# State-space layer, routed mixture of experts, then attention with feed-forward layer

A Trainium2 kernel in raw Bass, and a series of changes to it. Each change is traced through the code, then its result is given.

The kernel runs in phases over 4096 tokens: normalisation and gate scores, routing to slots, a state-space recurrence with shared experts, the routed experts, a weighted combine, and attention with a feed-forward layer. In `routed_experts`, `SLOT_BLOCKS` is 4096 * 6 / 128 + 64 = 256 blocks of 128 slots, worked in 64 rounds of `RING` = 4. For each block Pool gathers token rows into `xr[j]` and weights into `w[j]`, the tensor engine transposes and multiplies, the vector engine copies `tr` to `xT[j]` and forms `hid[j]`, the scalar engine applies `Silu` and copies `yp` to `yo[j]`, and the sync engine stores `yo[j]` to `slot_out`. SBUF buffers exist once per `j`, while the PSUM buffers `tr`, `gu` and `yp` exist twice and are shared by blocks `j` and `j + 2`. Every engine runs its own instruction stream, and explicit semaphores, one per stage and per `j`, order them by counts that grow with the round `i`.

## The inputs

The reference program's inputs, by name, type and shape:

~~~text
L0_attn_u: float32 [4, 1024, 256]
L0_attn_log_neg_real: float32 [64]
L0_attn_imag: float32 [64]
L0_attn_B_mat: float32 [64, 256]
L0_attn_C_mat: float32 [256, 64]
L0_attn_D: float32 [256]
L0_attn_gamma: float32 [256]
L0_attn_beta: float32 [256]
L0_ffn_gate_w: float32 [64, 256]
L0_ffn_gate_bias: float32 [64]
L0_ffn_eg_w: float32 [64, 128, 256]
L0_ffn_eu_w: float32 [64, 128, 256]
L0_ffn_ed_w: float32 [64, 256, 128]
L0_ffn_sg_w: float32 [256, 256]
L0_ffn_su_w: float32 [256, 256]
L0_ffn_sd_w: float32 [256, 256]
L1_attn_Wq: float32 [256, 1024]
L1_attn_bq: float32 [1024]
L1_attn_Wk: float32 [256, 1024]
L1_attn_bk: float32 [1024]
L1_attn_Wv: float32 [256, 1024]
L1_attn_bv: float32 [1024]
L1_attn_Wo: float32 [1024, 256]
L1_attn_bo: float32 [256]
L1_ffn_w_gate: int32 [768, 256]
L1_ffn_w_up: int32 [768, 256]
L1_ffn_w_down: int32 [256, 768]
~~~

## The kernel

This version passes the check below. Parts that the changes do not touch are left out, as marked.

~~~python
from contextlib import ExitStack
import concourse.bass as bass
from concourse import mybir
ALU = mybir.AluOpType
ACT = mybir.ActivationFunctionType
AX = mybir.AxisListType
F32 = mybir.dt.float32
I32 = mybir.dt.int32
P = 128
BATCH, SEQ, D = 4, 1024, 256
T = BATCH * SEQ
NT = T // P
DC = D // P
NS = 64
E, GROUPS, TOPG, TOPK = 64, 8, 4, 6
EG = E // GROUPS
INTER = 128
NSH = 2
SLOT_BLOCKS = T * TOPK // P + E
SLOTS = SLOT_BLOCKS * P
H, C = 16, 64
HC = H * C
HID = 768
HT = HID // P
QS = C + 2
EPS = 1e-5
LOG_SEQ = 10
TWO_PI_HI, TWO_PI_MID, TWO_PI_LO = 6.28125, 0.0019350051879882812, 3.019916050561733e-07
ROUND_MAGIC = 12582912.0
INV_TWO_PI = 0.15915494309189535
def view(ap, dims, offset=0):
    return bass.AP(tensor=ap.tensor, offset=ap.offset + offset, ap=[list(ap.ap[0])] + [list(d) for d in dims])
def wait(eng, sem, value):
    if isinstance(value, int) and value <= 0:
        return
    eng.wait_ge(sem, value)
def settle(eng, sem):
    eng.sem_inc(sem, 1)
class Chain:
    def __init__(self, eng, sem):
        self.eng, self.sem, self.n = eng, sem, 0
    def __call__(self, ins):
# ... lines 43 to 47 left out
    def join(self):
        self.eng.wait_ge(self.sem, self.n)
class Alloc:
    def __init__(self, nc, ctx, tag):
        self.nc, self.ctx, self.tag = nc, ctx, tag
    def sb(self, name, shape, dt=F32):
        return self.ctx.enter_context(self.nc.sbuf_tensor(f"{self.tag}_{name}", shape, dt))
    def ps(self, name, shape=(P, 512), dt=F32):
        return self.ctx.enter_context(self.nc.psum_tensor(f"{self.tag}_{name}", list(shape), dt))
    def sem(self, name):
        return self.ctx.enter_context(self.nc.semaphore(f"{self.tag}_{name}"))
def tokens(ap):
    return ap.rearrange("(n p) d -> p n d", p=P)
# ... lines 61 to 72 left out
        def _(pool):
            c = Chain(pool, s)
            c.mark(nc.gpsimd.memset(k.ident[:], 0.0))
            c.mark(nc.gpsimd.memset(k.upper[:], 1.0))
            c.mark(nc.gpsimd.memset(k.ones[:], 1.0))
            c.mark(nc.gpsimd.memset(k.tri8[:], 1.0))
            c.mark(nc.gpsimd.memset(k.top_half[:], 1.0))
            c.mark(nc.gpsimd.memset(k.minus_half[:], -0.5))
            c.join()
            c.mark(nc.gpsimd.affine_select(out=k.ident[:], in_=k.ident[:], compare_op=ALU.not_equal, fill=1.0,
                                           base=0, pattern=[[-1, P]], channel_multiplier=1))
            c.mark(nc.gpsimd.affine_select(out=k.upper[:], in_=k.upper[:], compare_op=ALU.is_gt, fill=0.0,
                                           base=0, pattern=[[1, P]], channel_multiplier=-1))
            c.mark(nc.gpsimd.affine_select(out=k.tri8[:], in_=k.tri8[:], compare_op=ALU.is_gt, fill=0.0,
                                           base=0, pattern=[[1, GROUPS], [-1, GROUPS]], channel_multiplier=0))
            c.mark(nc.gpsimd.affine_select(out=k.top_half[:], in_=k.top_half[:], compare_op=ALU.is_gt, fill=0.0,
                                           base=NS, pattern=[[0, 1]], channel_multiplier=-1))
            c.mark(nc.gpsimd.iota(k.iota_p[:], [[P, 2]], base=0, channel_multiplier=1,
                                  allow_small_or_imprecise_dtypes=True))
            c.mark(nc.gpsimd.iota(k.tokid[:], [[P, NT]], base=0, channel_multiplier=1,
                                  allow_small_or_imprecise_dtypes=True))
            c.join()
def normalise_and_score(nc, k, io, scratch):
    with ExitStack() as ctx:
# ... lines 97 to 108 left out
        PER = NT // 4
        with nc.Block() as block:
            @block.sync
            def _(sp):
                for q in range(4):
                    sp.dma_start(k.x[:, q * PER:(q + 1) * PER, :],
                                 tokens(io["u"])[:, q * PER:(q + 1) * PER, :]).then_inc(x_in[q], 16)
                sp.dma_start(gate_wT[:], io["gate_wT"].rearrange("(c p) e -> p c e", p=P)).then_inc(w_in, 16)
                sp.dma_start(k.gate_bias[:], io["gate_bias"].partition_broadcast(P)).then_inc(w_in, 16)
                for q in range(4):
                    sp.wait_ge(xn_done, (q + 1) * PER)
                    sp.dma_start(tokens(scratch["xn"])[:, q * PER:(q + 1) * PER, :],
                                 k.xn[:, q * PER:(q + 1) * PER, :]).then_inc(xn_out, 16)
                sp.wait_ge(xn_out, 64)
            @block.vector
            def _(dve):
                c = Chain(dve, dve_step)
                for n in range(NT):
                    if n % PER == 0:
                        dve.wait_ge(x_in[n // PER], 16)
                    c.mark(nc.vector.bn_stats(stats[:, n, :], k.x[:, n, :]))
                c.join()
                for n in range(NT):
                    nc.vector.bn_aggr(mv[:, n, :], stats[:, n, :]).then_inc(moments, 1)
                dve.wait_ge(pow_done, 1)
                for n in range(NT):
                    nc.vector.tensor_scalar(k.xn[:, n, :], k.x[:, n, :], mv[:, n, 0:1], rstd[:, n:n + 1],
                                            ALU.subtract, ALU.mult).then_inc(xn_done, 1)
            @block.gpsimd
            def _(pool):
                c = Chain(pool, pool_step)
                pool.wait_ge(moments, NT)
                c(nc.gpsimd.tensor_scalar(rstd[:], mv[:, :, 1], EPS, None, ALU.add))
                nc.gpsimd.tensor_tensor(rstd[:], rstd[:], k.minus_half[:], ALU.pow).then_inc(pow_done, 1)
            @block.tensor
            def _(pe):
                def score(n):
                    pe.wait_ge(evacuated, n + 1)
                    for c in range(DC):
                        ins = nc.tensor.matmul(logits[:, n, :], k.xnT[:, c, n * P:(n + 1) * P], gate_wT[:, c, :],
                                               start=(c == 0), stop=(c == DC - 1), skip_group_check=True)
                    ins.then_inc(logit_done, 1)
                pe.wait_ge(w_in, 32)
                for n in range(NT):
                    pe.wait_ge(xn_done, n + 1)
                    wait(pe, evacuated, n - 1)
                    for c in range(DC):
                        ins = nc.tensor.transpose(tr[n % 2][:, c, :], k.xn[:, n, c * P:(c + 1) * P], k.ident[:])
                    ins.then_inc(turned, 1)
                    if n:
                        score(n - 1)
                score(NT - 1)
            @block.scalar
            def _(act):
                for n in range(NT):
                    act.wait_ge(turned, n + 1)
                    nc.scalar.copy(k.xnT[:, :, n * P:(n + 1) * P], tr[n % 2][:]).then_inc(evacuated, 1)
                for q in range(4):
                    act.wait_ge(logit_done, NT)
                    nc.scalar.activation(k.score[:, q * 8:(q + 1) * 8, :], logits[:, q * 8:(q + 1) * 8, :],
                                         ACT.Sigmoid).then_inc(score_done, 1)
                act.wait_ge(score_done, 4)
def route(nc, k, io, scratch):
    with ExitStack() as ctx:
# ... lines 173 to 201 left out
        with nc.Block() as block:
            @block.gpsimd
            def _(pool):
                nc.gpsimd.memset(keep[:], 1.0).then_inc(masks, 1)
                nc.gpsimd.memset(keep_t[:], 1.0).then_inc(masks, 1)
                nc.gpsimd.memset(zeros[:], 0.0).then_inc(masks, 1)
                pool.wait_ge(masks, 3)
                nc.gpsimd.memset(view(keep[:], [[E, NT]]), 0.0).then_inc(masks, 1)
                nc.gpsimd.memset(keep_t[:, :, 0], 0.0).then_inc(masks, 1)
                pool.wait_ge(zeroed, 16)
                pool.wait_ge(slots_done, 1)
                for n in range(NT):
                    for j in range(TOPK):
                        nc.gpsimd.indirect_dma_start(
                            scratch["slot_token"], bass.IndirectOffsetOnAxis(ap=k.slot[:, n, j:j + 1], axis=0),
                            k.tokid[:, n:n + 1], None).then_inc(scattered, 16)
                pool.wait_ge(scattered, 16 * NT * TOPK)
            @block.sync
            def _(sp):
                sp.wait_ge(masks, 3)
                sp.dma_start(scratch["slot_token"].rearrange("(p s) o -> p (s o)", p=P), zeros[:]).then_inc(zeroed, 16)
                sp.wait_ge(zeroed, 16)
                sp.wait_ge(scattered, 16 * NT * TOPK)
                sp.dma_start(tab[:], scratch["slot_token"].rearrange("(c b s) o -> b c (s o)", c=2, s=P)
                             ).then_inc(tab_in, 16)
            @block.vector
            def _(dve):
# ... lines 229 to 299 left out
                dve.wait_ge(widx_done, 1)
                dve.wait_ge(turned, 2)
                c(v.tensor_copy(k.slot_tok[:], all_[:].rearrange("p n e -> p (n e)")[:, 512:512 + 2 * P]))
            @block.tensor
            def _(pe):
                pe.wait_ge(sel_done, 1)
                for q in range(4):
                    ins = nc.tensor.matmul(cum[:, q * 8:(q + 1) * 8, :], k.upper[:], sel[:, q * 8:(q + 1) * 8, :],
                                           start=True, stop=True)
                ins.then_inc(cum_done, 1)
                for q in range(4):
                    ins = nc.tensor.matmul(all_[:, q * 8:(q + 1) * 8, :], k.ones[:], sel[:, q * 8:(q + 1) * 8, :],
                                           start=True, stop=True)
                ins.then_inc(cum_done, 1)
                pe.wait_ge(diag_done, 2)
                ins = nc.tensor.matmul(all_[:].rearrange("p n e -> p (n e)")[:, 0:2 * P], k.ones[:],
                                       diag[:].rearrange("p c b -> p (c b)"), start=True, stop=True)
                ins.then_inc(bexp_done, 1)
                pe.wait_ge(tab_in, 16)
                for h in range(2):
                    nc.tensor.transpose(all_[:].rearrange("p n e -> p (n e)")[:, 512 + h * P:512 + (h + 1) * P],
                                        tab[:, h, :], k.ident[:]).then_inc(turned, 1)
def recurrence_and_shared(nc, k, io, scratch):
    with ExitStack() as ctx:
# ... lines 324 to 349 left out
        NW = 11
        HALF = SEQ // 512
        with nc.Block() as block:
            @block.sync
            def _(sp):
                for h in range(2):
                    half = slice(h * NS, (h + 1) * NS)
                    sp.dma_start(vec[half, 0:1], io["log_neg_real"]).then_inc(w_in, 16)
                    sp.dma_start(vec[half, 1:2], io["imag"]).then_inc(w_in, 16)
                    sp.dma_start(cT[half, :], io["cT"]).then_inc(w_in, 16)
                    sp.dma_start(bT[:, :, half], io["bT"].rearrange("(c p) n -> p c n", p=P)).then_inc(w_in, 16)
                for dst, name in ((d1, "D"), (gamma, "gamma"), (beta, "beta")):
                    sp.dma_start(dst[:], io[name].partition_broadcast(P)).then_inc(w_in, 16)
                sp.dma_start(sgT[:], io["sgT"].rearrange("(c p) i -> p c i", p=P)).then_inc(w_in, 16)
                sp.dma_start(suT[:], io["suT"].rearrange("(c p) i -> p c i", p=P)).then_inc(w_in, 16)
                sp.dma_start(sdT[:], io["sdT"].rearrange("(c p) h -> p c h", p=P)).then_inc(w_in, 16)
            W_ALL = 16 * 14
            @block.scalar
            def _(act):
                act.wait_ge(w_in, W_ALL)
                c = Chain(act, act_step)
                c(nc.scalar.activation(sv[:, 0:1], vec[:, 0:1], ACT.Exp))
                nc.scalar.activation(sv[:, 1:2], sv[:, 0:1], ACT.Exp, scale=-1.0).then_inc(e_done, 1)
                act.wait_ge(ang_done, 1)
                c.mark(nc.scalar.activation(sn[:], ang[:], ACT.Sin))
                nc.scalar.activation(cs[:], kk[:], ACT.Sin).then_inc(trig_done, 1)
                act.wait_ge(act_step, 2)
                for q in range(T // 512):
                    for i in range(NSH):
                        n = q * NSH + i
                        act.wait_ge(g_done, n + 1)
                        wait(act, sh_done, n - 1)
                        nc.scalar.activation(sg[:, n % 2, :], gps[:], ACT.Silu).then_inc(silu_done, 1)
            @block.gpsimd
            def _(pool):
                pool.wait_ge(w_in, W_ALL)
                c = Chain(pool, pool_step)
                c(nc.gpsimd.tensor_scalar(d1[:], d1[:], 1.0, None, ALU.add))
                for n in range(NT):
                    nc.gpsimd.tensor_tensor(xs[:, n, :], k.xn[:, n, :], d1[:], ALU.mult).then_inc(skip_done, 1)
                for n in range(NT):
                    c.mark(nc.gpsimd.tensor_tensor(k.x[:, n, :], k.x[:, n, :], beta[:], ALU.add))
                c.join()
                pool.wait_ge(moments, NT)
                c(nc.gpsimd.tensor_scalar(rstd[:], mv[:, :, 1], EPS, None, ALU.add))
                nc.gpsimd.tensor_tensor(rstd[:], rstd[:], k.minus_half[:], ALU.pow).then_inc(pow_done, 1)
            @block.vector
            def _(dve):
                v = nc.vector
                c = Chain(dve, dve_step)
                dve.wait_ge(w_in, W_ALL)
                for m in range(LOG_SEQ):
                    c.mark(v.tensor_scalar(ang[:, m:m + 1], vec[:, 1:2], float(2 ** m), None, ALU.mult))
# ... lines 403 to 450 left out
                def shared(q):
                    for i in range(NSH):
                        n = q * NSH + i
                        dve.wait_ge(silu_done, n + 1)
                        wait(dve, sy_done, 4 * (q - 1))
                        v.tensor_tensor(sh[:, q % 2, i, :], sg[:, n % 2, :], ups[:], ALU.mult).then_inc(sh_done, 1)
                def add_shared(n):
# ... lines 458 to 460 left out
                for b in range(BATCH):
# ... lines 462 to 466 left out
                    if b >= 2:
                        dve.wait_ge(y_done, 8 * (b - 1))
                    c(v.tensor_tensor_scan(hs[:, b % 2, :], r.to_broadcast([P, SEQ]), bu[:, b % 2, :], 0.0,
                                           ALU.mult, ALU.add))
                    v.tensor_tensor(hs[:, b % 2, :], hs[:, b % 2, :], rot[:], ALU.mult).then_inc(hs_done, 1)
                    for n in range(8 * b, 8 * b + 8):
                        dve.wait_ge(y_done, n + 1)
                        dve.wait_ge(skip_done, n + 1)
                        v.tensor_tensor(xs[:, n, :], xs[:, n, :], y[n % 2][:], ALU.add).then_inc(u_done, 1)
# ... lines 476 to 496 left out
            def _(pe):
                pe.wait_ge(w_in, W_ALL)
                def states_in(b):
                    for h in range(HALF):
                        n = b * HALF + h
                        wait(pe, z_free, n - 1)
                        for c in range(DC):
                            ins = nc.tensor.matmul(z[h][:], bT[:, c, :], k.xnT[:, c, n * 512:(n + 1) * 512],
# ... lines 505 to 507 left out
                for b in range(BATCH):
# ... lines 509 to 511 left out
                    for j in range(8):
                        n = 8 * b + j
                        wait(pe, u_done, n - 1)
                        nc.tensor.matmul(y[n % 2][:], hs[:, b % 2, j * P:(j + 1) * P], cT[:],
                                         start=True, stop=True).then_inc(y_done, 1)
                def up(q):
                    for i in range(NSH):
                        n = q * NSH + i
                        wait(pe, sh_done, n)
                        for dst, w in ((ups, suT), (gps, sgT)):
                            for c in range(DC):
                                ins = nc.tensor.matmul(dst[:], w[:, c, i * P:(i + 1) * P],
                                                       k.xnT[:, c, q * 512:(q + 1) * 512],
                                                       start=(c == 0), stop=(c == DC - 1))
                        ins.then_inc(g_done, 1)
                def down(q):
                    pe.wait_ge(sh_done, NSH * (q + 1))
                    for j in range(4):
                        n = 4 * q + j
                        wait(pe, sy_free, n - 1)
                        for i in range(NSH):
                            ins = nc.tensor.matmul(y[n % 2][:], sh[:, q % 2, i, j * P:(j + 1) * P], sdT[:, i, :],
                                                   start=(i == 0), stop=(i == NSH - 1))
                        ins.then_inc(sy_done, 1)
                pe.wait_ge(u_done, NT)
                up(0)
                for q in range(T // 512):
                    if q + 1 < T // 512:
                        up(q + 1)
                    down(q)
def routed_experts(nc, k, io, scratch):
    RING = 4
    with ExitStack() as ctx:
        a = Alloc(nc, ctx, "moe")
        w = [a.sb(f"w{j}", [P, 3 * D]) for j in range(RING)]
        xr = [a.sb(f"x{j}", [P, D]) for j in range(RING)]
        xT = [a.sb(f"xT{j}", [P, DC, P]) for j in range(RING)]
        gate = [a.sb(f"gate{j}", [P, P]) for j in range(RING)]
        hid = [a.sb(f"hid{j}", [P, P]) for j in range(RING)]
        yo = [a.sb(f"yo{j}", [P, D]) for j in range(RING)]
        wi = [a.sb(f"wi{j}", [P, 1], I32) for j in range(RING)]
        xi = [a.sb(f"xi{j}", [P, 1], I32) for j in range(RING)]
        tr = [a.ps(f"tr{j}", [P, DC, P]) for j in range(2)]
        gu = [a.ps(f"gu{j}", [P, 2, P]) for j in range(2)]
        yp = [a.ps(f"yp{j}", [P, D]) for j in range(2)]
        idx_ready, w_in, x_in, turned, xT_ready, gu_done, gate_ready, hid_ready, y_done, y_ready, y_out = (
            [a.sem(f"{s}{j}") for j in range(RING)]
            for s in ("idx", "w_in", "x_in", "turned", "xT", "gu", "gate", "hid", "y_done", "y_ready", "y_out"))
        weights = io["experts"]
        pool_settled, sp_settled = a.sem("pool_settled"), a.sem("sp_settled")
        with nc.Block() as block:
            @block.gpsimd
            def _(pool):
                with pool.Fori(0, SLOT_BLOCKS // RING) as i:
                    for j in range(RING):
                        b = i * RING + j
                        pool.wait_ge(w_in[j], i * 16)
                        pool.wait_ge(x_in[j], i * 16)
                        pool.tensor_copy(wi[j][:], k.weight_row[:, bass.ds(b, 1)]).then_inc(idx_ready[j], 1)
                        pool.tensor_copy(xi[j][:], k.slot_tok[:, bass.ds(b, 1)]).then_inc(idx_ready[j], 1)
                        pool.wait_ge(idx_ready[j], i * 2 + 2)
                        pool.wait_ge(turned[j], i)
                        settle(pool, pool_settled)
                        pool.indirect_dma_start(xr[j][:], None, scratch["xn"],
                                                bass.IndirectOffsetOnAxis(ap=xi[j][:], axis=0)).then_inc(x_in[j], 16)
                        pool.wait_ge(y_done[j], i)
                        settle(pool, pool_settled)
                        pool.indirect_dma_start(w[j][:], None, weights,
                                                bass.IndirectOffsetOnAxis(ap=wi[j][:], axis=0)).then_inc(w_in[j], 16)
            @block.tensor
            def _(pe):
                def turn(j, i):
                    pe.wait_ge(x_in[j], i * 16 + 16)
                    if j >= 2:
                        pe.wait_ge(xT_ready[j - 2], i + 1)
                    else:
                        pe.wait_ge(xT_ready[j + 2], i)
                    for c in range(DC):
                        ins = nc.tensor.transpose(tr[j % 2][:, c, :], xr[j][:, c * P:(c + 1) * P], k.ident[:])
                    ins.then_inc(turned[j], 1)
                def up(j, i):
                    pe.wait_ge(xT_ready[j], i + 1)
                    pe.wait_ge(w_in[j], i * 16 + 16)
                    if j >= 2:
                        pe.wait_ge(hid_ready[j - 2], i + 1)
                    else:
                        pe.wait_ge(hid_ready[j + 2], i)
                    for s in range(2):
                        for c in range(DC):
                            ins = nc.tensor.matmul(gu[j % 2][:, s, :], w[j][:, (2 * s + c) * P:(2 * s + c + 1) * P],
                                                   xT[j][:, c, :], start=(c == 0), stop=(c == DC - 1))
                    ins.then_inc(gu_done[j], 1)
                def down(j, i):
                    pe.wait_ge(hid_ready[j], i + 1)
                    if j >= 2:
                        pe.wait_ge(y_ready[j - 2], i + 1)
                    else:
                        pe.wait_ge(y_ready[j + 2], i)
                    nc.tensor.matmul(yp[j % 2][:], hid[j][:], w[j][:, 2 * D:3 * D], start=True,
                                     stop=True).then_inc(y_done[j], 1)
                with pe.Fori(0, SLOT_BLOCKS // RING) as i:
                    for j in range(RING + 2):
                        if j < RING:
                            turn(j, i)
                        if 1 <= j <= RING:
                            up(j - 1, i)
                        if j >= 2:
                            down(j - 2, i)
            @block.scalar
            def _(act):
                with act.Fori(0, SLOT_BLOCKS // RING) as i:
                    for j in range(RING + 1):
                        if j < RING:
                            act.wait_ge(gu_done[j], i + 1)
                            act.wait_ge(hid_ready[j], i)
                            nc.scalar.activation(gate[j][:], gu[j % 2][:, 0, :], ACT.Silu).then_inc(gate_ready[j], 1)
                        if j >= 1:
                            act.wait_ge(y_done[j - 1], i + 1)
                            act.wait_ge(y_out[j - 1], i * 16)
                            nc.scalar.copy(yo[j - 1][:], yp[(j - 1) % 2][:]).then_inc(y_ready[j - 1], 1)
            @block.vector
            def _(dve):
                with dve.Fori(0, SLOT_BLOCKS // RING) as i:
                    for j in range(RING + 1):
                        if j < RING:
                            dve.wait_ge(turned[j], i + 1)
                            dve.wait_ge(gu_done[j], i)
                            nc.vector.tensor_copy(xT[j][:], tr[j % 2][:]).then_inc(xT_ready[j], 1)
                        if j >= 1:
                            dve.wait_ge(gate_ready[j - 1], i + 1)
                            dve.wait_ge(y_done[j - 1], i)
                            nc.vector.tensor_tensor(hid[j - 1][:], gate[j - 1][:], gu[(j - 1) % 2][:, 1, :],
                                                    ALU.mult).then_inc(hid_ready[j - 1], 1)
            @block.sync
            def _(sp):
                rows = scratch["slot_out"].rearrange("(b p) d -> p b d", p=P)
                with sp.Fori(0, SLOT_BLOCKS // RING) as i:
                    for j in range(RING):
                        sp.wait_ge(y_ready[j], i + 1)
                        settle(sp, sp_settled)
                        sp.dma_start(rows[:, bass.ds(i * RING + j, 1), :], yo[j][:].unsqueeze(1)).then_inc(y_out[j], 16)
                for j in range(RING):
                    sp.wait_ge(y_out[j], 16 * (SLOT_BLOCKS // RING))
def combine(nc, k, io, scratch):
    with ExitStack() as ctx:
        a = Alloc(nc, ctx, "cmb")
        RING = 4
        y = [a.sb(f"y{j}", [P, TOPK, D]) for j in range(RING)]
        bo = a.sb("bo", [P, D])
        stats, mv, rstd = a.sb("stats", [P, NT, 6]), a.sb("mv", [P, NT, 2]), a.sb("rstd", [P, NT])
        xT = a.sb("xT", [P, RING, DC, P])
        tr = [a.ps(f"tr{j}", [P, DC, P]) for j in range(2)]
        summed, moments, pow_done, xn_done, turned, evacuated, x2_done, x2_out, bo_in = (
            a.sem(s) for s in ("summed", "moments", "pow", "xn", "turned", "evac", "x2", "x2_out", "bo_in"))
        y_in, xT_out = ([a.sem(f"{s}{j}") for j in range(RING)] for s in ("y_in", "xT_out"))
        dve_step, pool_step = a.sem("dve"), a.sem("pool")
        with nc.Block() as block:
            @block.gpsimd
            def _(pool):
                for n in range(NT):
                    wait(pool, summed, n - RING + 1)
                    for j in range(TOPK):
                        pool.indirect_dma_start(y[n % RING][:, j, :], None, scratch["slot_out"],
                                                bass.IndirectOffsetOnAxis(ap=k.slot[:, n, j:j + 1], axis=0)
                                                ).then_inc(y_in[n % RING], 16)
                c = Chain(pool, pool_step)
                pool.wait_ge(moments, NT)
                c(nc.gpsimd.tensor_scalar(rstd[:], mv[:, :, 1], EPS, None, ALU.add))
                nc.gpsimd.tensor_tensor(rstd[:], rstd[:], k.minus_half[:], ALU.pow).then_inc(pow_done, 1)
            @block.vector
            def _(dve):
                v = nc.vector
                c = Chain(dve, dve_step)
                for n in range(NT):
                    dve.wait_ge(y_in[n % RING], 16 * TOPK * (n // RING + 1))
                    for j in range(TOPK):
                        ins = v.scalar_tensor_tensor(out=k.x[:, n, :], in0=y[n % RING][:, j, :],
                                                     scalar=k.choice_w[:, j, n:n + 1], in1=k.x[:, n, :],
                                                     op0=ALU.mult, op1=ALU.add)
                        if j < TOPK - 1:
                            c(ins)
                    ins.then_inc(summed, 1)
                    dve.wait_ge(summed, n + 1)
                    c.mark(v.bn_stats(stats[:, n, :], k.x[:, n, :]))
                c.join()
                for n in range(NT):
                    v.bn_aggr(mv[:, n, :], stats[:, n, :]).then_inc(moments, 1)
                dve.wait_ge(pow_done, 1)
                for n in range(NT):
                    v.tensor_scalar(k.xn[:, n, :], k.x[:, n, :], mv[:, n, 0:1], rstd[:, n:n + 1],
                                    ALU.subtract, ALU.mult).then_inc(xn_done, 1)
                dve.wait_ge(xn_done, NT)
                dve.wait_ge(bo_in, 16)
                for q in range(4):
                    v.tensor_tensor(k.x[:, q * 8:(q + 1) * 8, :], k.x[:, q * 8:(q + 1) * 8, :],
                                    view(bo[:], [[0, 8], [1, D]]), ALU.add).then_inc(x2_done, 1)
            @block.tensor
            def _(pe):
                for n in range(NT):
                    pe.wait_ge(xn_done, n + 1)
                    wait(pe, evacuated, n - 1)
                    for c in range(DC):
                        ins = nc.tensor.transpose(tr[n % 2][:, c, :], k.xn[:, n, c * P:(c + 1) * P], k.ident[:])
                    ins.then_inc(turned, 1)
            @block.scalar
            def _(act):
                for n in range(NT):
                    act.wait_ge(turned, n + 1)
                    wait(act, xT_out[n % RING], 16 * (n // RING))
                    nc.scalar.copy(xT[:, n % RING], tr[n % 2][:]).then_inc(evacuated, 1)
            @block.sync
            def _(sp):
                sp.dma_start(bo[:], io["bo"].partition_broadcast(P)).then_inc(bo_in, 16)
                for n in range(NT):
                    sp.wait_ge(evacuated, n + 1)
                    sp.dma_start(scratch["xT"][n], xT[:, n % RING].rearrange("p c t -> p (c t)")
                                 ).then_inc(xT_out[n % RING], 16)
                sp.dma_start(scratch["xT"][NT], xT[:, RING - 1].rearrange("p c t -> p (c t)")
                             ).then_inc(xT_out[RING - 1], 16)
                for q in range(4):
                    sp.wait_ge(x2_done, q + 1)
                    sp.dma_start(tokens(scratch["x2"])[:, q * 8:(q + 1) * 8, :],
                                 k.x[:, q * 8:(q + 1) * 8, :]).then_inc(x2_out, 16)
                sp.wait_ge(x2_out, 64)
                for j in range(RING):
                    sp.wait_ge(xT_out[j], 16 * (NT // RING + (j == RING - 1)))
# ... lines 738 to 760 left out
CHUNKS, CHUNK_CAP = plan_chunks()
NCH = len(CHUNKS)
S_RING, PV_RING = 5, 3
assert NCH % S_RING == 0 and NCH % PV_RING == 0
NPROJ = 6
NTR = 2
NUP = HT // 2
FOLD = [True] * NCH
def attention_and_ffn(nc, k, io, scratch):
    with ExitStack() as ctx:
# ... lines 771 to 791 left out
        up_ps, misc = a.ps("up"), a.ps("misc")
        w_in, dequant, x2_in, y_out, padded = (a.sem(s) for s in ("w_in", "dequant", "x2_in", "y_out", "padded"))
        xT_in = [a.sem(f"xT_in{u}") for u in range(2)]
        proj_done, proj_out, qk_ready, max_step, mult_done, sub_done, exp_done, pv_done, fold_done = (
            a.sem(s) for s in ("proj_done", "proj_out", "qk_ready", "max_step", "mult", "sub", "exp", "pv", "fold"))
        num_done, den_done, recip_done, attn_done, turned, turned_out = (
            a.sem(s) for s in ("num_done", "den_done", "recip", "attn", "turned", "turned_out"))
        up_done, up_out, silu_done, hid_done, acc_done, y_ready, settled = (
            a.sem(s) for s in ("up_done", "up_out", "silu", "hid", "acc", "y_ready", "settled"))
        stage = [s_buf[i][:, 0:DC * HID].bitcast(I32) for i in range(3)]
        with nc.Block() as block:
            @block.sync
            def _(sp):
                for i, name in enumerate(("WqT", "WkT", "WvT")):
                    sp.dma_start(wqkv[i][:], io[name].rearrange("(c p) n -> p c n", p=P)).then_inc(w_in, 16)
                for i, name in enumerate(("bq", "bk", "bv")):
                    sp.dma_start(bias[i][:], io[name].partition_broadcast(P)).then_inc(w_in, 16)
                sp.dma_start(wo[:], io["Wo"].rearrange("(c p) n -> p c n", p=P)).then_inc(w_in, 16)
                for i, (name, c) in enumerate((("wgT", DC), ("wuT", DC), ("wdT", HT))):
                    sp.dma_start(stage[i].rearrange("p (c n) -> p c n", c=c),
                                 io[name].rearrange("(c p) n -> p c n", p=P)).then_inc(w_in, 16)
            @block.vector
            def _(dve):
                dve.wait_ge(w_in, 160)
                v = nc.vector
                for i, w in enumerate((wgT, wuT, wdT)):
                    v.tensor_scalar(w[:].rearrange("p c n -> p (c n)"), stage[i], 1.0 / 127.0, None,
                                    ALU.mult).then_inc(dequant, 1)
                for t in (q[0], q[1], kk[0], kk[1], mx[0], mx[1], mn):
                    v.memset(t[:], 0.0).then_inc(padded, 1)
                v.memset(keep_max[:], 0.0).then_inc(padded, 1)
                v.memset(keep_min[:], 0.0).then_inc(padded, 1)
                dve.wait_ge(padded, 9)
                v.memset(keep_max[:, :, 0], -3.0e38).then_inc(padded, 1)
                v.memset(keep_min[:, :, 0], 3.0e38).then_inc(padded, 1)
                dve.wait_ge(padded, 11)
                dve.wait_ge(dequant, 3)
        def tile_loop(eng, tile):
            tile(0, 0)
            tile(1, 1)
# ... lines 832 to 838 left out
        PROJ_AT, TURN_AT, ACC_AT = 2, 8, 10
        EVAC_AT, MAX_AT, ATTN_AT, OUT_AT = 6, 12, 2, 15
        TURN_OUT_AT = 11
        with nc.Block() as block:
            @block.sync
            def _(sp):
                def load(t, u):
                    if not isinstance(t, int) or t >= 2:
                        sp.wait_ge(up_done, (t - 1) * NUP)
                        settle(sp, settled)
                    sp.dma_start(xT[u][:].rearrange("p c t -> p (c t)"),
                                 scratch["xT"][bass.ds(t, 1)].rearrange("o p n -> (o p) n")).then_inc(xT_in[u], 16)
                def finish(t):
                    wait(sp, y_ready, t)
                    settle(sp, settled)
                    sp.dma_start(x2[:], tokens(scratch["x2"])[:, bass.ds(t, 1), :].rearrange("p o d -> p (o d)")
                                 ).then_inc(x2_in, 16)
                    sp.wait_ge(y_ready, t + 1)
                    settle(sp, settled)
                    sp.dma_start(tokens(io["out"])[:, bass.ds(t, 1), :].rearrange("p o d -> p (o d)"), out_sb[:]
                                 ).then_inc(y_out, 16)
                def tile(t, u):
                    load(t + 1, 1 - u)
                    if not first(t):
                        finish(t - 1)
                load(0, 0)
                tile_loop(sp, tile)
                finish(NT - 1)
                sp.wait_ge(y_out, 16 * NT)
            @block.gpsimd
            def _(pool):
                def tile(t, u):
                    pool.wait_ge(qk_ready, 4 * (t + 1))
                    for c, (groups, size) in enumerate(CHUNKS):
                        wait(pool, den_done, t * NCH + c + 1 - S_RING)
                        for d, n, off in groups:
                            ins = nc.gpsimd.tensor_tensor(view(s_buf[c % S_RING][:], [[2 * n, H], [n, 2], [1, n]], off),
                                                          view(q[u][:], [[QS, H], [1, 2], [1, n]], d),
                                                          view(kk[u][:], [[QS, H], [0, 2], [1, n]]), ALU.mult)
                        ins.then_inc(mult_done, 1)
                tile_loop(pool, tile)
            @block.scalar
            def _(act):
                def turn_out(t, r):
                    act.wait_ge(turned, t * NTR + r + 1)
                    nc.scalar.copy(attnT[:, 4 * r:4 * r + 4, :].rearrange("p c t -> p (c t)"), misc[:]
                                   ).then_inc(turned_out, 1)
                def tile(t, u):
                    for c, (groups, size) in enumerate(CHUNKS):
                        act.wait_ge(sub_done, t * NCH + c + 1)
                        nc.scalar.activation(s_buf[c % S_RING][:, 0:size], s_buf[c % S_RING][:, 0:size], ACT.Exp,
                                             scale=C ** -0.5).then_inc(exp_done, 1)
                        if c < NUP:
                            act.wait_ge(up_done, t * NUP + c + 1)
                            wait(act, hid_done, t)
                            nc.scalar.copy(gu_sb[:, c].rearrange("p s h t -> p (s h t)"), up_ps[:]).then_inc(up_out, 1)
                        if TURN_OUT_AT <= c < TURN_OUT_AT + NTR and not first(t):
                            turn_out(t - 1, c - TURN_OUT_AT)
                    act.wait_ge(up_out, (t + 1) * NUP)
                    wait(act, acc_done, t)
                    nc.scalar.activation(hid[:], gu_sb[:, :, 0], ACT.Silu).then_inc(silu_done, 1)
                tile_loop(act, tile)
                for r in range(NTR):
                    turn_out(NT - 1, r)
            @block.vector
            def _(dve):
# ... lines 905 to 911 left out
                def times_v(t, u, c):
                    dve.wait_ge(exp_done, t * NCH + c + 1)
                    wait(dve, num_done, t * NCH + c + 1 - PV_RING)
                    for d, n, off in CHUNKS[c][0]:
                        ins = v.tensor_tensor(view(pv_buf[c % PV_RING][:], [[2 * n, H], [n, 2], [1, n]], off),
# ... lines 917 to 928 left out
                def evacuate(t, u, b):
# ... lines 930 to 933 left out
                    if which < 2:
                        wait(dve, mult_done, (t - 1) * NCH)
                    else:
                        wait(dve, pv_done, (t - 1) * NCH)
                    ins = v.tensor_tensor(dst[:, heads, 0:C], proj[b % 2][:].rearrange("p (h c) -> p h c", c=C),
                                          bias[which][:, half * 512:half * 512 + 512].rearrange(
# ... lines 940 to 944 left out
                def maxima(t, u):
                    flat = lambda x: x[:].rearrange("p h c -> p (h c)")
                    wait(dve, sub_done, (t - 1) * NCH)
                    dve.wait_ge(proj_out, t * NPROJ + 4)
                    v.tensor_tensor_scan(flat(mx[u]), flat(keep_max), flat(kk[u]), 0.0, ALU.add, ALU.max
# ... lines 950 to 958 left out
                def divide(t):
                    dve.wait_ge(den_done, (t + 1) * NCH)
                    wait(dve, turned, t * NTR)
                    v.reciprocal(attn[:], den[:].rearrange("p h c -> p (h c)")).then_inc(recip_done, 1)
                    dve.wait_ge(recip_done, t + 1)
                    v.tensor_tensor(attn[:], num[:].rearrange("p h c -> p (h c)"), attn[:], ALU.mult
                                    ).then_inc(attn_done, 1)
                def output(t):
                    dve.wait_ge(acc_done, t + 1)
                    dve.wait_ge(x2_in, 16 * (t + 1))
                    wait(dve, y_out, 16 * t)
                    v.tensor_tensor(out_sb[:], misc[:, 0:D], x2[:], ALU.add).then_inc(y_ready, 1)
                def tile(t, u):
                    for s in range(NCH + 3):
# ... lines 973 to 995 left out
            def _(pe):
                def project(t, u, b):
                    pe.wait_ge(xT_in[u], 8 * (t - u) + 16)
                    wait(pe, proj_out, t * NPROJ + b - 1)
                    which, half = b // 2, b % 2
                    for c in range(DC):
# ... lines 1002 to 1005 left out
                def up(t, u, r):
                    pe.wait_ge(xT_in[u], 8 * (t - u) + 16)
                    wait(pe, up_out, t * NUP + r)
                    for s, w in enumerate((wgT, wuT)):
                        for h in range(2):
# ... lines 1011 to 1033 left out
                def turn(t, r):
                    pe.wait_ge(attn_done, t + 1)
                    wait(pe, turned_out, t * NTR + r)
                    if r == 0:
                        wait(pe, y_ready, t)
                    for c in range(4):
                        ins = nc.tensor.transpose(misc[:, c * P:(c + 1) * P],
                                                  attn[:, (4 * r + c) * P:(4 * r + c + 1) * P], k.ident[:])
                    ins.then_inc(turned, 1)
                def down(t):
                    pe.wait_ge(turned_out, (t + 1) * NTR)
# ... lines 1045 to 1051 left out
                def tile(t, u):
                    up(t, u, 0)
                    wait(pe, attn_done, t)
                    for c in range(NCH):
                        sums(t, c)
# ... lines 1057 to 1094 left out
def kernel(**inputs):
# ... lines 1096 to 1117 left out
    io = {n: nc.dram_tensor(n, v.shape, mybir.dt.from_np(v.dtype), kind="ExternalInput").ap()
          for n, v in arrays.items()}
    io["out"] = nc.dram_tensor("out", (T, D), F32, kind="ExternalOutput").ap()
    scratch = {n: nc.dram_tensor(n, shape, F32).ap() for n, shape in (
# ... lines 1122 to 1127 left out
~~~

## The check

Each version is built for the chip and then run in the instruction-level simulator with its race detector on. The run must end, and the outputs must be finite and agree with the reference within bounds. A version can fail by a data race (a PSUM bank conflict among them), a semaphore race, a deadlock, NaN or inf, wrong values, a read of memory that it has not written, or a refusal by the build. The simulator fills memory that was never written with NaN and refuses most reads of bytes that still belong to an earlier tile.

## Change 1, to the kernel above

~~~diff
--- before.py
+++ after.py
@@ -559,25 +559,30 @@
             for s in ("idx", "w_in", "x_in", "turned", "xT", "gu", "gate", "hid", "y_done", "y_ready", "y_out"))
         weights = io["experts"]
         pool_settled, sp_settled = a.sem("pool_settled"), a.sem("sp_settled")
+        def block_loop(eng, blocks):
+            blocks(0)
+            with eng.Fori(1, SLOT_BLOCKS // RING) as i:
+                blocks(i)
         with nc.Block() as block:
             @block.gpsimd
             def _(pool):
-                with pool.Fori(0, SLOT_BLOCKS // RING) as i:
+                def blocks(i):
                     for j in range(RING):
                         b = i * RING + j
-                        pool.wait_ge(w_in[j], i * 16)
-                        pool.wait_ge(x_in[j], i * 16)
+                        wait(pool, w_in[j], i * 16)
+                        wait(pool, x_in[j], i * 16)
                         pool.tensor_copy(wi[j][:], k.weight_row[:, bass.ds(b, 1)]).then_inc(idx_ready[j], 1)
                         pool.tensor_copy(xi[j][:], k.slot_tok[:, bass.ds(b, 1)]).then_inc(idx_ready[j], 1)
                         pool.wait_ge(idx_ready[j], i * 2 + 2)
-                        pool.wait_ge(turned[j], i)
+                        wait(pool, turned[j], i)
                         settle(pool, pool_settled)
                         pool.indirect_dma_start(xr[j][:], None, scratch["xn"],
                                                 bass.IndirectOffsetOnAxis(ap=xi[j][:], axis=0)).then_inc(x_in[j], 16)
-                        pool.wait_ge(y_done[j], i)
+                        wait(pool, y_done[j], i)
                         settle(pool, pool_settled)
                         pool.indirect_dma_start(w[j][:], None, weights,
                                                 bass.IndirectOffsetOnAxis(ap=wi[j][:], axis=0)).then_inc(w_in[j], 16)
+                block_loop(pool, blocks)
             @block.tensor
             def _(pe):
                 def turn(j, i):
@@ -595,7 +600,7 @@
                     if j >= 2:
                         pe.wait_ge(hid_ready[j - 2], i + 1)
                     else:
-                        pe.wait_ge(hid_ready[j + 2], i)
+                        wait(pe, hid_ready[j + 2], i)
                     for s in range(2):
                         for c in range(DC):
                             ins = nc.tensor.matmul(gu[j % 2][:, s, :], w[j][:, (2 * s + c) * P:(2 * s + c + 1) * P],
@@ -606,10 +611,10 @@
                     if j >= 2:
                         pe.wait_ge(y_ready[j - 2], i + 1)
                     else:
-                        pe.wait_ge(y_ready[j + 2], i)
+                        wait(pe, y_ready[j + 2], i)
                     nc.tensor.matmul(yp[j % 2][:], hid[j][:], w[j][:, 2 * D:3 * D], start=True,
                                      stop=True).then_inc(y_done[j], 1)
-                with pe.Fori(0, SLOT_BLOCKS // RING) as i:
+                def blocks(i):
                     for j in range(RING + 2):
                         if j < RING:
                             turn(j, i)
@@ -617,39 +622,43 @@
                             up(j - 1, i)
                         if j >= 2:
                             down(j - 2, i)
+                block_loop(pe, blocks)
             @block.scalar
             def _(act):
-                with act.Fori(0, SLOT_BLOCKS // RING) as i:
+                def blocks(i):
                     for j in range(RING + 1):
                         if j < RING:
                             act.wait_ge(gu_done[j], i + 1)
-                            act.wait_ge(hid_ready[j], i)
+                            wait(act, hid_ready[j], i)
                             nc.scalar.activation(gate[j][:], gu[j % 2][:, 0, :], ACT.Silu).then_inc(gate_ready[j], 1)
                         if j >= 1:
                             act.wait_ge(y_done[j - 1], i + 1)
-                            act.wait_ge(y_out[j - 1], i * 16)
+                            wait(act, y_out[j - 1], i * 16)
                             nc.scalar.copy(yo[j - 1][:], yp[(j - 1) % 2][:]).then_inc(y_ready[j - 1], 1)
+                block_loop(act, blocks)
             @block.vector
             def _(dve):
-                with dve.Fori(0, SLOT_BLOCKS // RING) as i:
+                def blocks(i):
                     for j in range(RING + 1):
                         if j < RING:
                             dve.wait_ge(turned[j], i + 1)
-                            dve.wait_ge(gu_done[j], i)
+                            wait(dve, gu_done[j], i)
                             nc.vector.tensor_copy(xT[j][:], tr[j % 2][:]).then_inc(xT_ready[j], 1)
                         if j >= 1:
                             dve.wait_ge(gate_ready[j - 1], i + 1)
-                            dve.wait_ge(y_done[j - 1], i)
+                            wait(dve, y_done[j - 1], i)
                             nc.vector.tensor_tensor(hid[j - 1][:], gate[j - 1][:], gu[(j - 1) % 2][:, 1, :],
                                                     ALU.mult).then_inc(hid_ready[j - 1], 1)
+                block_loop(dve, blocks)
             @block.sync
             def _(sp):
                 rows = scratch["slot_out"].rearrange("(b p) d -> p b d", p=P)
-                with sp.Fori(0, SLOT_BLOCKS // RING) as i:
+                def blocks(i):
                     for j in range(RING):
                         sp.wait_ge(y_ready[j], i + 1)
                         settle(sp, sp_settled)
                         sp.dma_start(rows[:, bass.ds(i * RING + j, 1), :], yo[j][:].unsqueeze(1)).then_inc(y_out[j], 16)
+                block_loop(sp, blocks)
                 for j in range(RING):
                     sp.wait_ge(y_out[j], 16 * (SLOT_BLOCKS // RING))
 def combine(nc, k, io, scratch):
~~~

The change runs round 0 of `routed_experts` ahead of each engine's loop through `block_loop`, starts `Fori` at 1, and sends many waits through `wait`. Two things are to be checked: whether every wait the peeled round issues with the constant `i = 0`, those in `turn` included, is acceptable and can be met, and whether the peeled round and loop together cover every block once with matching semaphore counts.

`wait` returns without emitting anything when its value is an `int` of zero or less, so `blocks(0)` drops every zero count sent through it. Two direct zero counts remain: `pe.wait_ge(xT_ready[j + 2], i)` in `turn` for `j` 0 and 1. A semaphore that nothing has incremented holds 0, and 0 >= 0 is true, so both are met.

The other waits of round 0 ask for 1, 2 or 16. Pool's gathers need only its own two `idx_ready` increments. `turn(2, 0)` needs the copy that follows `turn(0, 0)`, `up(2, 0)` needs `hid_ready[0]`, which follows `up(0, 0)`, and `down(2, 0)` needs `y_ready[0]`, which follows `down(0, 0)`. Each producer is issued before its consumer.

`SLOT_BLOCKS // RING` is 64. `blocks(0)` takes blocks 0 to 3, and `Fori(1, 64)` takes 4 to 255. Inside the loop `i` is a runtime value, so `wait` emits. Each round adds 1 to `turned[j]` and 16 to `x_in[j]`, `w_in[j]` and `y_out[j]` whether peeled or looped. The counts therefore match `i`, and `y_out[j]` ends at the awaited 1024.

Verdict: it passes the check.

Result: the version passed the check.

## Change 2, on top of change 1

This one passes the check and is taken as given; a later change starts from it.

~~~diff
--- before.py
+++ after.py
@@ -590,7 +590,7 @@
                     if j >= 2:
                         pe.wait_ge(xT_ready[j - 2], i + 1)
                     else:
-                        pe.wait_ge(xT_ready[j + 2], i)
+                        wait(pe, xT_ready[j + 2], i)
                     for c in range(DC):
                         ins = nc.tensor.transpose(tr[j % 2][:, c, :], xr[j][:, c * P:(c + 1) * P], k.ident[:])
                     ins.then_inc(turned[j], 1)
~~~

## Change 3, on top of change 2

~~~diff
--- before.py
+++ after.py
@@ -653,12 +653,11 @@
             @block.sync
             def _(sp):
                 rows = scratch["slot_out"].rearrange("(b p) d -> p b d", p=P)
-                def blocks(i):
+                with sp.Fori(0, SLOT_BLOCKS // RING) as i:
                     for j in range(RING):
                         sp.wait_ge(y_ready[j], i + 1)
                         settle(sp, sp_settled)
                         sp.dma_start(rows[:, bass.ds(i * RING + j, 1), :], yo[j][:].unsqueeze(1)).then_inc(y_out[j], 16)
-                block_loop(sp, blocks)
                 for j in range(RING):
                     sp.wait_ge(y_out[j], 16 * (SLOT_BLOCKS // RING))
 def combine(nc, k, io, scratch):
~~~

The change gives the sync engine a single `sp.Fori` from 0 again, while the other engines keep `block_loop`. Two things are to be checked: whether the sync engine's waits on `y_ready[j]` and its `y_out[j]` increments agree round by round with the scalar engine's peeled sequence, and whether `bass.ds(i * RING + j, 1)` still reaches every block of `slot_out` once.

The scalar engine's `blocks(0)` adds 1 to each `y_ready[j]`, and rounds 1 to 63 of its loop add 1 each, so the count is `r + 1` after round `r`. The sync loop asks for `i + 1`: 1 at `i = 0`, which the peeled copy into `yo[j]` supplies, and one more each round. Each store adds 16, so `y_out[j]` is 16 * (r + 1) after round `r`. The scalar engine asks for `i * 16` before it overwrites `yo[j - 1]`, which is the stores of rounds 0 to `i - 1`; in its peeled round there is no store to await and `wait` emits nothing. Copies of round `i` need stores of round `i - 1`, and stores of round `i` need copies of round `i`, so no circle forms.

`SLOT_BLOCKS // RING` is 64. With `i` from 0 to 63 and `j` from 0 to 3, `i * RING + j` takes 0 to 255 once each. Pool selects its index columns by the same expression, so `yo[j]` holds the block stored there. The 64 stores per `j` add 1024, which the closing wait asks for.

Verdict: it passes the check.

Result: the version passed the check.

## Change 4, to the kernel above

~~~diff
--- before.py
+++ after.py
@@ -595,7 +595,7 @@
                     if j >= 2:
                         pe.wait_ge(hid_ready[j - 2], i + 1)
                     else:
-                        pe.wait_ge(hid_ready[j + 2], i)
+                        wait(pe, hid_ready[j + 2], i)
                     for s in range(2):
                         for c in range(DC):
                             ins = nc.tensor.matmul(gu[j % 2][:, s, :], w[j][:, (2 * s + c) * P:(2 * s + c + 1) * P],
@@ -606,10 +606,10 @@
                     if j >= 2:
                         pe.wait_ge(y_ready[j - 2], i + 1)
                     else:
-                        pe.wait_ge(y_ready[j + 2], i)
+                        wait(pe, y_ready[j + 2], i)
                     nc.tensor.matmul(yp[j % 2][:], hid[j][:], w[j][:, 2 * D:3 * D], start=True,
                                      stop=True).then_inc(y_done[j], 1)
-                with pe.Fori(0, SLOT_BLOCKS // RING) as i:
+                def blocks(i):
                     for j in range(RING + 2):
                         if j < RING:
                             turn(j, i)
~~~

The change sends two tensor-engine waits, on `hid_ready[j + 2]` and `y_ready[j + 2]`, through `wait`, and replaces the `pe.Fori` header with the function header `def blocks(i)`. Two things are to be checked: whether `wait` keeps the ordering on `gu` and `yp` for each `i` passed, and whether the tensor engine issues every round that increments `turned`, `gu_done` and `y_done`.

`wait` drops only an `int` of zero or less; for any other value it calls `eng.wait_ge(sem, value)`. Inside `up` and `down`, `hid_ready[j + 2]` and `y_ready[j + 2]` would therefore still guard `gu` and `yp` in every round that has an earlier reader. The value `i` reaches these functions only as the argument of `blocks`.

`def blocks(i):` now encloses all calls of `turn`, `up` and `down`, and no line calls the tensor engine's `blocks`. Python defines the function and issues nothing, so the tensor engine issues none of this phase's waits, transposes or products. `turned[j]`, `gu_done[j]` and `y_done[j]` are incremented only in those three functions and stay at 0.

Pool's round 0 passes, since its waits ask for 0 or for its own two `idx_ready` increments, and it gathers all four blocks. In round 1 it stops at `pool.wait_ge(turned[j], i)` for `j = 0`, needing 1. The vector engine stops in round 0 at `turned[0]` >= 1, the scalar engine at `gu_done[0]` >= 1, and the sync engine at `y_ready[0]` >= 1, which only the stopped scalar engine adds. None of these four engines can move again, so the phase deadlocks.

Verdict: it deadlocks.

Result: the version deadlocked.

~~~text
DeadlockException: Deadlock detected!
simulate(): machine quiescent with 5 timeline(s) still parked — deadlock:
  The program has branches, so an instruction said to be still to come may never run.
  Core 0: PL is stuck at I-2358 (EventSemaphore, just before kernel.py:575): moe_turned0 (Sem162) is 0 and must be >= 1. Nothing found on this core adds to it.
  Core 0: DVE is stuck at I-2487 (EventSemaphore, just before kernel.py:639): moe_turned0 (Sem162) is 0 and must be >= 1. Nothing found on this core adds to it.
  Core 0: ACT is stuck at I-2450 (EventSemaphore, just before kernel.py:627): moe_gu0 (Sem170) is 0 and must be >= 1. Nothing found on this core adds to it.
[cut]
~~~
